# A change to a kernel

A Trainium2 kernel in raw Bass for eight cores. Each change is traced through the code before it is run; then its result is given, and at the end why.

## The inputs

From the reference program:

~~~python
kernel_name = 'mk_adaln_d1_jaxref_r8_7ec6e3'
~~~

The reference program's inputs, by name, type and shape, before any split over the cores:

~~~text
L0_attn_hidden_states: float32 [4, 1024, 256]
L0_attn_W_qkv: float32 [256, 8192]
L0_attn_W_z: float32 [256, 4096]
L0_attn_W_b: float32 [256, 32]
L0_attn_W_a: float32 [256, 32]
L0_attn_conv_w: float32 [8192, 4]
L0_attn_conv_b: float32 [8192]
L0_attn_dt_bias: float32 [32]
L0_attn_A_log: float32 [32]
L0_attn_norm_gamma: float32 [128]
L0_attn_W_out: float32 [4096, 256]
L0_ffn_w_gate_up: float32 [2048, 256]
L0_ffn_w_down: float32 [256, 1024]
L0_c: float32 [4, 256]
L0_wmod: float32 [256, 1536]
~~~

## The kernel

This version passes the check below. Parts that the changes do not touch are left out, as marked.

~~~python
from contextlib import ExitStack
from typing import NamedTuple
import numpy as np
import concourse.bass as bass
from concourse import mybir
F32 = mybir.dt.float32
BF16 = mybir.dt.bfloat16
ALU = mybir.AluOpType
ACT = mybir.ActivationFunctionType
CORES = 8
P = 128
BATCH, SEQ, D = 4, 1024, 256
KH, VH = 16, 32
C = 128
NC = 4
TOK = C * NC
HALVES = SEQ // TOK
NCC = HALVES * NC
KD = D // P
KEY_DIM = KH * P
CONV_K = 4
TAIL = CONV_K - 1
INTER = 1024
NI = INTER // P
NU = 2 * NC
BL = 32
NBL = C // BL
SB = 16
NSB = C // SB
SOLVE_OPS = 2 * (SB - 1)
# ... lines 31 to 36 stand in the diff
VEC = (0, 1, 3, 4)
ITEMS = HALVES * KH
POOL_SETUP = 16
WC = KD * 2 * P + 2 * D
class Item(NamedTuple):
    n: int
    @property
    def full(self):
        return self.n % HALVES == 1
    @property
    def f(self):
        return self.n // HALVES
    @property
    def k(self):
        return self.n // HALVES
    @property
    def p(self):
        return self.n % 2
    @property
    def w(self):
        return self.f % 2
    @property
    def r(self):
        return self.n % RING
    @property
    def l(self):
        return self.n % 3
    @property
    def m(self):
        return self.n // 2
    @property
    def half(self):
        return self.n % HALVES
    @property
    def first(self):
        return 0 if self.full else 1
    def before(self, of_prefix, of_full):
        return of_prefix * (self.n - self.f) + of_full * self.f
    def part(self, i):
        return self.before(3, 4) + i - self.first + 1
    def tap(self, i, j):
        return self.before(9, 12) + 3 * (i - self.first) + j
def adaln_block(nc, x, has_prefix, w_qkv, w_ba_in, w_c, conv_in, dt_bias, a_log, gamma, w_gu, w_down, cond, w_mod, out):
    ctx = ExitStack()
    def sb(name, shape, dt=F32):
        return ctx.enter_context(nc.sbuf_tensor(name, shape, dt))
    def sem(name):
        return ctx.enter_context(nc.semaphore(name))
    def need(eng, sem, value):
        if value > 0:
            eng.wait_ge(sem, value)
    with ctx:
        mask_incl = sb("mask_incl", [P, P])
        mask_after = sb("mask_after", [P, P])
        ident = sb("ident", [P, P])
# ... lines 92 to 97 left out
        conv_par = sb("conv_par", [P, KH, 4, 5])
        w_ba = sb("w_ba", [P, KD, 2 * VH])
        dt_b = sb("dt_b", [P, VH])
        neg_exp_a = sb("neg_exp_a", [P, VH])
# ... lines 102 to 107 left out
        ht = [sb(f"ht{t}", [P, KD, TOK]) for t in range(HALVES)]
        stats = sb("stats", [P, NCC + NC, 6])
        mean_var = sb("mean_var", [P, NCC + NC, 2])
        rstd = sb("rstd", [P, NCC + NC])
        table = sb("table", [P, 5, NCC, VH])
        states = sb("states", [P, KH, 2 * P])
        tails = sb("tails", [P, KH, 4, TAIL])
# ... lines 115 to 118 left out
        qt = [sb(f"qt{r}", [P, TOK]) for r in range(RING)]
        kt = [sb(f"kt{r}", [P, TOK]) for r in range(RING)]
        ktok = [sb(f"ktok{r}", [P, NC, P]) for r in range(RING)]
        pt = [sb(f"pt{r}", [P, NU, C]) for r in range(RING)]
        vs_all = sb("vs", [P, RING, NU, P])
        vs = [vs_all[:, r, :, :] for r in range(RING)]
        sca = [sb(f"sca{r}", [P, 8 * NC]) for r in range(RING)]
        lt = [sb(f"lt{l}", [P, NU, C]) for l in range(3)]
# ... lines 127 to 133 stand in the diff
        vt = sb("vt", [P, 2, TOK])
        ff_th = vt
        dec = sb("dec", [P, NU, C])
        kkm = sb("kkm", [P, NC, C])
        kqm = sb("kqm", [P, NC, C])
        ss = sb("ss", [P, 2 * NC])
        sums = sb("sums", [P, 2 * NC])
        rs = sb("rs", [P, 2 * NC])
        rk2 = sb("rk2", [P, 3 * NC])
        solve_tmp = sb("solve_tmp", [NU * NSB, SB * SB // 4 + SB])
        l_diag = sb("l_diag", [P, NU, C])
        t16t_diag = sb("t16t_diag", [P, NU, C])
# ... lines 146 to 157 left out
        sg = sb("sg", [P, NC, 2 * P])
        ob = sb("ob", [P, 2, 2 * P])
        ssq = sb("ssq", [P, 2, 2])
        rr = sb("rr", [P, 2, 2])
        gt = sb("gt", [P, 2, P])
        got = sb("got", [P, 2, P])
        def flat(t):
            return t[:, :, :].rearrange("p a b -> p (a b)")
# ... lines 166 to 172 stand in the diff
        wgu_t = flat(cv_th).rearrange("p (k o) -> p k o", k=KD)
        wd_t = flat(raw)[:, 0:NI * D].rearrange("p (i d) -> p i d", i=NI)
        cond_rows = tmpq
        gate_sign = flat(lt[2])[:, 0:2 * D].rearrange("p (g d) -> p g d", g=2)
        au, th_b = (flat(lt[2])[:, 512 + i * NCC * VH:512 + (i + 1) * NCC * VH].rearrange("p (c h) -> p c h", c=NCC)
                    for i in range(2))
        a_abs, a_exp = (flat(kqm)[:, i * NCC * VH:(i + 1) * NCC * VH].rearrange("p (c h) -> p c h", c=NCC) for i in range(2))
# ... lines 180 to 185 stand in the diff
        X, Q, V, J = R = [ctx.enter_context(nc.psum_tensor(name, [P, 512], F32)) for name in ("x_", "q_", "v_", "j_")]
        names = """pool_setup in_small in_cond in_wmod in_x0 in_x1 in_x1_again in_ffn in_conv scratch_zero bank_zero
# ... lines 188 to 196 stand in the diff
        t16_ready q0_done q0_ready t32_done t32_ready
        mdiag t64_diag q1_done q1_ready m12_done t21_done m12_ready t21_ready q2_done q2_ready m2_done minv_ready
        s_masked ks_done qs_done r_ready tq_ready w_done ue_ready u_ready su_done pu_done s_upd o_ready
        z_done z_ready sg_ready og_ready sq_acc rr_eps rr_ready gt_ready gtr_done got_ready y_done"""
        S = {n: sem(n) for n in names.split()}
        wa_in, wc_in = [S["wa0"], S["wa1"]], [S["wc0"], S["wc1"]]
        def slots(slot):
            def item(n):
                return Item(n) if 0 <= n < ITEMS else None
            for t in range(ITEMS + 5):
                slot(*(item(t - stage) for stage in range(6)))
        def full(item):
            return item is not None and item.full
        def unit(h, c):
            return h * NC + c
        def scalar_of(a, which, c, h):
            return table[:, which, a.half * NC + c, 2 * a.k + h:2 * a.k + h + 1]
        block = ctx.enter_context(nc.Block())
        @block.sync
        def _(sp):
# ... lines 217 to 224 left out
            sp.dma_start(dt_b[:, :], dt_bias.rearrange("(a h) -> a h", a=1).to_broadcast([P, VH])).then_inc(S["in_small"], 16)
            sp.dma_start(neg_exp_a[:, :], a_log.rearrange("(a h) -> a h", a=1).to_broadcast([P, VH])).then_inc(S["in_small"], 16)
            def load_wa(a):
                need(sp, S["proj_done"], (a.n - 1) * 4)
                sp.dma_start(wa[a.p][:, :, :], w_qkv[a.k]).then_inc(wa_in[a.p], 16)
            load_wa(Item(0))
            sp.dma_start(conv_par[:, :, :, :], conv_in).then_inc(S["in_conv"], 16)
            sp.wait_ge(S["pool_setup"], POOL_SETUP)
            sp.dma_start(t_scr, minv[0][0:NU * NBL, :, :].rearrange("p u i -> p (u i)")).then_inc(S["scratch_zero"], 16)
            sp.wait_ge(S["scratch_zero"], 16)
            def diagonal(b):
# ... lines 236 to 241 stand in the diff
                need(sp, S["lb_in"], n * 32)
                for b in range(NBL):
                    sp.dma_start(l_scr.rearrange("(u b) (j i) -> b j u i", b=NBL, i=BL)[b],
                                 lt[s.l][diagonal(b), :, diagonal(b)]).then_inc(S["lb_out"], 16)
                sp.wait_ge(S["lb_out"], (n + 1) * 16 * NBL)
                need(sp, S["solve_step"], (n - 1) * SOLVE_OPS)
                for half in range(2):
                    ps, hs = half_blocks(half)
                    sp.dma_start(blocks[s.p][ps, :].rearrange("u (j i) -> u j i", i=SB),
                                 l_scr.rearrange("u (j i) -> u j i", i=BL)[:, hs, hs]).then_inc(S["lb_in"], 16)
            def blocks_apart(v):
                need(sp, S["q0_done"], v.n)
                for b in range(NBL):
                    sp.dma_start(l_diag[diagonal(b), :, diagonal(b)], lt[v.l][diagonal(b), :, diagonal(b)]
                                 ).then_inc(S["ld_in"], 16)
            def solved_back(v):
# ... lines 258 to 261 left out
                for half in range(2):
                    ps, hs = half_blocks(half)
# ... lines 264 to 270 left out
                    sp.dma_start(t16t_diag[diagonal(b), :, diagonal(b)],
                                 t_scr.rearrange("(u b) (c i) -> b c u i", b=NBL, i=BL)[b]).then_inc(S["t16d_in"], 16)
            def load_wc(d):
                need(sp, S["y_done"], (d.f - 1) * NC)
                sp.dma_start(wc[d.w][:, :], w_c[d.k]).then_inc(wc_in[d.w], 16)
            def slot(a, s, v, d, c, o):
                if v is not None:
# ... lines 278 to 283 stand in the diff
                    load_wc(s)
                if a is not None:
                    blocks_out(a)
            slots(slot)
            sp.wait_ge(S["silu_done"], 7 * KH)
            sp.dma_start(wgu_t, w_gu).then_inc(S["in_ffn"], 16)
            sp.dma_start(wd_t, w_down).then_inc(S["in_ffn"], 16)
            sp.wait_ge(S["pu_done"], (KH - 1) * NC)
# ... lines 292 to 294 left out
        def _(pool):
# ... lines 296 to 302 left out
            setup(pool.memset(ident[:, :], 0.0))
            setup(pool.memset(ones[:, :], 1.0), True)
            setup(pool.affine_select(out=ident[:, :], in_=ident[:, :], compare_op=ALU.not_equal, fill=1.0,
                                     base=0, pattern=[[-1, P]], channel_multiplier=1))
            for m in (mask_incl, mask_after):
                setup(pool.memset(m[:, :], 1.0))
            setup(pool.memset(eye_blocks[:, :], 0.0), True)
            setup(pool.affine_select(out=mask_incl[:, :], in_=mask_incl[:, :], compare_op=ALU.is_ge, fill=0.0,
                                     base=0, pattern=[[1, P]], channel_multiplier=-1))
            setup(pool.affine_select(out=mask_after[:, :], in_=mask_after[:, :], compare_op=ALU.is_gt, fill=0.0,
# ... lines 313 to 327 left out
            for t in range(HALVES):
                deviations(t, t * NC, (t + 1) * NC)
            pool.wait_ge(S["thb_ready"], 1)
            pool.tensor_scalar(table[:, BETA, :, :], th_b[:, :, :], 0.5, 0.5, ALU.mult, ALU.add).then_inc(S["beta_ready"], 1)
            pool.wait_ge(S["beta_ready"], 1)
            pool.wait_ge(S["g_ready"], 1)
            pool.wait_ge(S["exp_ready"], 2)
            pool.wait_ge(S["in_small"], 16 * 5)
            def head(a):
                pool.wait_ge(S["conv_tap"], a.before(9, 12))
                if a.full:
                    pool.wait_ge(S["tail_saved"], a.k + 1)
# ... lines 340 to 352 stand in the diff
                                   ALU.mult, ALU.mult).then_inc(S["tail_saved"], 1)
            def key_scalars(s):
                n, r = s.n, s.r
                base = n * 8
                pool.wait_ge(S["ssk_ready"], n * NC + NC)
                need(pool, S["ue_ready"], (n - 3) * NU)
                if s.full:
# ... lines 360 to 373 left out
                cs = slice(s.half * NC, (s.half + 1) * NC)
                for h in range(2):
                    pool.tensor_tensor(sca[r][:, NAA + h * NC:NAA + (h + 1) * NC], rk2[:, 2 * NC:3 * NC],
                                       table[:, BETA, cs, 2 * s.k + h], ALU.mult).then_inc(S["sc_ready"], 1)
                pool.wait_ge(S["sc_ready"], n * 2 + 2)
                for h in range(2):
                    pool.tensor_tensor(sca[r][:, NAR + h * NC:NAR + (h + 1) * NC], sca[r][:, NAA + h * NC:NAA + (h + 1) * NC],
                                       table[:, EXP_REST, cs, 2 * s.k + h], ALU.mult).then_inc(S["scal_k"], 1)
            def query_scalars(s):
# ... lines 383 to 393 left out
                cs = slice(s.half * NC, (s.half + 1) * NC)
                for h in range(2):
                    pool.tensor_tensor(sca[r][:, EGQ + h * NC:EGQ + (h + 1) * NC], sca[r][:, RQ:RQ + NC],
                                       table[:, EXP_G, cs, 2 * s.k + h], ALU.mult).then_inc(S["scq_ready"], 1)
# ... lines 398 to 425 left out
                                       ).then_inc(S["gt_ready"], 1)
            def slot(a, s, v, d, c, o):
                if full(o):
                    step(o, 3)
                if a is not None:
                    head(a)
                if full(c):
# ... lines 433 to 439 stand in the diff
                    mask_state(c)
                if a is not None and not a.full:
                    save_tail(a)
                if full(c):
                    step(c, 1)
                if a is not None:
                    key_scalars(a)
# ... lines 447 to 453 left out
            deviations(HALVES, NCC, NCC + NC)
        @block.scalar
        def _(act):
# ... lines 457 to 459 left out
            act.activation(neg_exp_a[:, :], neg_exp_a[:, :], ACT.Exp).then_inc(S["a_decay"], 1)
            def modulate(t, dst, banks, v):
                act.wait_ge(S["mod_ready"], 3)
                for k in range(KD):
                    act.wait_ge(S["ht_psum"], t * KD + k + 1)
                    act.activation(dst[:, k, :], banks[k][:, :], ACT.Identity, bias=mod_t[:, v, k:k + 1],
                                   scale=mod_t[:, v + 1, k:k + 1]).then_inc(S["ht_ready"], 1)
            for t in range(HALVES):
                modulate(t, ht[t], R[2 * t:2 * t + 2], 0)
            ba = PB[0][:, :].rearrange("p (c h) -> p c h", c=NCC)
            act.wait_ge(S["ba_done"], 1)
            act.wait_ge(S["au_ready"], 1)
            act.activation(th_b[:, :, :], ba[:, :, 0:VH], ACT.Tanh, scale=0.5).then_inc(S["thb_ready"], 1)
            act.activation(a_abs, au[:, :, :], ACT.Abs).then_inc(S["abs_ready"], 1)
            act.wait_ge(S["abs_ready"], 1)
            act.activation(a_exp, a_abs, ACT.Exp, scale=-1.0).then_inc(S["aexp_ready"], 1)
# ... lines 476 to 478 left out
            act.wait_ge(S["cum_done"], 1)
            act.activation(table[:, EXP_G:EXP_ALL, :, :].rearrange("p e c h -> p (e c h)"), PB[1][:, :], ACT.Exp
                           ).then_inc(S["exp_ready"], 1)
            act.activation(table[:, EXP_ALL, :, :].rearrange("p c h -> p (c h)"), R[2][:, 0:NCC * VH], ACT.Exp
                           ).then_inc(S["exp_ready"], 1)
            act.wait_ge(S["in_conv"], 16)
            def evacuate(a, i):
                act.wait_ge(S["proj_done"], a.n * 4 + i + 1)
                if a.n > 0:
                    front = Item(a.n - 1)
                    act.wait_ge(S["silu_done"], front.part(max(i, front.first)))
                    if i == 0:
                        act.wait_ge(S["tail_saved"], a.n - a.f)
                if i < a.first:
                    act.activation(raw[:, i, TOK:TOK + TAIL], PB[i % 2][:, 0:TAIL], ACT.Copy).then_inc(S["raw_in"], 1)
                    return
# ... lines 495 to 506 stand in the diff
                act.wait_ge(S["conv_tap"], a.tap(i, 3))
                act.activation(th[:, i, :], cv[:, i, :], ACT.Tanh, scale=0.5).then_inc(S["th_ready"], 1)
            def k_rows(s):
                n = s.n
                act.wait_ge(S["kt_done"], n + 1)
                need(act, S["su_done"], (n - 3) * NC)
                act.activation(ktok[s.r][:, :, :], PB[1][:, :].rearrange("p (c i) -> p c i", c=NC), ACT.Copy
# ... lines 514 to 520 left out
            def k_products(s):
                act.wait_ge(S["kk_done"], s.n + 1)
                need(act, S["lt_ready"], s.n * NU)
                act.activation(kkm[:, :, :], PB[0][:, :].rearrange("p (c i) -> p c i", c=NC), ACT.Copy
                               ).then_inc(S["kkm_ready"], 1)
            def q_sums(s):
                act.wait_ge(S["qt_done"], s.f + 1)
                need(act, S["scal_q"], s.f * 3)
                for c in range(NC):
                    act.activation(squares[:, :, :], PB[0][:, c * P:(c + 1) * P].rearrange("p (a b) -> p a b", a=NC), ACT.Square,
                                   accum_out=sums[:, c:c + 1]).then_inc(S["ssq_ready"], 1)
                    act.wait_ge(S["ssq_ready"], s.f * NC + c + 1)
            def v_rows(s, h):
# ... lines 534 to 537 left out
                for c in range(NC):
                    act.activation(vs[r][:, unit(h, c), :], PB[h][:, c * P:(c + 1) * P], ACT.Copy,
                                   scale=sca[r][:, NK + c:NK + c + 1]).then_inc(S["vs_ready"], 1)
            def blocks_of(bank, rows=slice(0, P)):
                return bank[rows, 0:NU * BL].rearrange("p (u i) -> p u i", u=NU)
            def joined32(d):
                act.wait_ge(S["t32_done"], d.n + 1)
                need(act, S["q1_done"], d.n)
                act.activation(t32[:, :, :], blocks_of(J), ACT.Copy).then_inc(S["t32_ready"], 1)
# ... lines 547 to 552 left out
            def coupling32(d):
                act.wait_ge(S["q1_done"], d.n + 1)
                need(act, S["t21_done"], d.n)
                act.activation(q1s[:, :, :], blocks_of(J), ACT.Copy).then_inc(S["q1_ready"], 1)
            def joined64(d):
                act.wait_ge(S["m12_done"], d.n + 1)
                for b in range(2):
                    lo, mid = 64 * b, 64 * b + BL
                    act.activation(minv[d.p][lo:mid, :, mid:mid + BL], blocks_of(J, slice(lo, mid)), ACT.Copy
                                   ).then_inc(S["m12_ready"], 1)
            def lower64(d):
                act.wait_ge(S["t21_done"], d.n + 1)
                act.activation(t64[BL:64, :, 0:BL], blocks_of(J, slice(BL, 64)), ACT.Copy).then_inc(S["t21_ready"], 1)
            def couplings64(d):
                act.wait_ge(S["q2_done"], d.n + 1)
                act.activation(q2s[64:P, :, :], J[64:P, :].rearrange("p (u i) -> p u i", u=NU), ACT.Copy
                               ).then_inc(S["q2_ready"], 1)
            def joined128(d):
                act.wait_ge(S["m2_done"], d.n + 1)
                act.activation(minv[d.p][0:64, :, 64:P], J[0:64, :].rearrange("p (u i) -> p u i", u=NU), ACT.Copy
# ... lines 573 to 586 left out
            def new_values(c, j):
# ... lines 588 to 591 left out
                for h in range(2):
                    e = NAR + h * NC + j
                    act.activation(us_end[:, h, :], X[:, (2 + h) * P:(3 + h) * P], ACT.Copy, scale=sca[c.r][:, e:e + 1]
                                   ).then_inc(S["ue_ready"], 1)
                if c.full:
                    need(act, S["pu_done"], c.f * NC + j)
                    for h in range(2):
                        e = NAA + h * NC + j
                        act.activation(us[:, h, :], X[:, (2 + h) * P:(3 + h) * P], ACT.Copy, scale=sca[c.r][:, e:e + 1]
# ... lines 601 to 613 left out
            def slot(a, s, v, d, c, o):
# ... lines 615 to 633 left out
                    lower64(d)
                if c is not None:
                    new_values(c, 3)
                if full(c):
                    decayed_q(c, 3)
                if a is not None:
                    tanh(a, 1)
                if d is not None:
# ... lines 642 to 653 stand in the diff
                    flush(o, 3)
                if full(c):
                    flush(c, 0)
                    square_sums(c, 2)
                if a is not None:
                    k_products(a)
                if d is not None:
                    new_values(d, 0)
# ... lines 662 to 688 left out
            modulate(HALVES, ht[1], R[0:2], 2)
            for i in range(NI):
                bank = PB[0] if i % 2 == 0 else R[2]
# ... lines 692 to 697 left out
        def _(dve):
            def layernorm(src, dst, t):
# ... lines 700 to 706 left out
                for c in range(NC):
                    e = t * NC + c
                    dve.tensor_scalar(dst[:, c, :], src[:, c, :], mean_var[:, e, 0:1], rstd[:, e:e + 1], ALU.subtract, ALU.mult
# ... lines 710 to 721 left out
            for t, (name, src) in enumerate((("in_x0", xp), ("in_x1", xt))):
                dve.wait_ge(S[name], 16)
                layernorm(src, hn[t], t)
# ... lines 725 to 732 left out
            ba = PB[0][:, :].rearrange("p (c h) -> p c h", c=NCC)
            dve.wait_ge(S["ba_done"], 1)
            dve.tensor_tensor(au[:, :, :], ba[:, :, VH:2 * VH], dt_b[:, :].unsqueeze(1).to_broadcast([P, NCC, VH]), ALU.add
                              ).then_inc(S["au_ready"], 1)
            dve.wait_ge(S["aln_ready"], 1)
            dve.wait_ge(S["au_ready"], 1)
            dve.scalar_tensor_tensor(out=au[:, :, :], in0=au[:, :, :], scalar=0.0, in1=a_ln,
                                     op0=ALU.max, op1=ALU.add).then_inc(S["g_mul"], 1)
            dve.wait_ge(S["g_mul"], 1)
# ... lines 742 to 747 stand in the diff
            dve.wait_ge(S["gate_step"], 1)
            dve.tensor_scalar(gate_sign[:, :, :], gate_sign[:, :, :], -1.0, None, ALU.add).then_inc(S["gate_step"], 1)
            dve.wait_ge(S["gate_step"], 2)
            dve.tensor_tensor(gate_b[:, :, :], rows, gate_sign[:, :, :], ALU.mult).then_inc(S["gate_step"], 1)
            dve.wait_ge(S["gate_step"], 3)
            dve.scalar_tensor_tensor(out=gate_b[:, :, :], in0=gate_b[:, :, :], scalar=GATE_MIN, in1=gate_sign[:, :, :],
                                     op0=ALU.max, op1=ALU.mult).then_inc(S["gate_step"], 1)
            dve.tensor_reduce(out=ident_bl[:, :], in_=ident[:, :].rearrange("p (b c) -> p c b", c=BL), op=ALU.add,
                              axis=mybir.AxisListType.X).then_inc(S["eye_ready"], 1)
            dve.wait_ge(S["eye_ready"], 1)
            dve.tensor_copy(q0s[:, :, :], ident_bl[:, :].unsqueeze(1).to_broadcast([P, NU, BL])).then_inc(S["eye_ready"], 1)
            dve.tensor_reduce(out=second_half[:, :], in_=ident_bl[:, SB:BL], op=ALU.add, axis=mybir.AxisListType.X
# ... lines 760 to 763 left out
            def taps(a, lo, hi):
                for step in range(max(lo, 3 * a.first), hi):
                    i, j = step // TAIL, step % TAIL + 1
                    if j == 1:
                        dve.wait_ge(S["raw_in"], a.n * 4 + i + 1)
                        dve.wait_ge(S["conv_start"], a.part(i))
                        dve.wait_ge(S["head_ready"], a.n + 1)
                    else:
                        dve.wait_ge(S["conv_tap"], a.tap(i, j - 1))
                    dve.scalar_tensor_tensor(out=cv[:, i, :], in0=raw[:, i, TAIL - j:TAIL - j + TOK],
                                             scalar=conv_par[:, a.k, i, j:j + 1], in1=cv[:, i, :], op0=ALU.mult, op1=ALU.add
                                             ).then_inc(S["conv_tap"], 1)
            def silu(s, i):
# ... lines 777 to 786 left out
                dve.wait_ge(S["th_ready"], s.part(i))
                dve.scalar_tensor_tensor(out=dst, in0=th[:, i, :], scalar=1.0, in1=cv[:, i, :],
                                         op0=ALU.add, op1=ALU.mult).then_inc(S["silu_done"], 1)
            def mask_kq(s):
                dve.wait_ge(S["kq_done"], s.f + 1)
                dve.tensor_tensor(kqm[:, :, :], PB[1][:, :].rearrange("p (c i) -> p c i", c=NC),
                                  mask_incl[:, :].unsqueeze(1).to_broadcast([P, NC, C]), ALU.mult).then_inc(S["kqm_ready"], 1)
            def systems(s, h):
# ... lines 795 to 801 stand in the diff
                    u, e = unit(h, c), NAA + h * NC + c
                    dve.scalar_tensor_tensor(out=lt[s.l][:, u, :], in0=kkm[:, c, :], scalar=sca[s.r][:, e:e + 1],
                                             in1=dec[:, u, :], op0=ALU.mult, op1=ALU.mult).then_inc(S["lt_ready"], 1)
            def products(s, h):
                dve.wait_ge(S["kqm_ready"], s.f + 1)
                need(dve, S["pu_done"], (s.f - 1) * NC)
                us_ = slice(h * NC, (h + 1) * NC)
                dve.tensor_tensor(pt[s.r][:, us_, :], kqm[:, :, :], dec[:, us_, :], ALU.mult).then_inc(S["pt_ready"], 1)
            def solve(v, lo, hi):
# ... lines 811 to 817 left out
                for e in range(lo, hi):
                    j = e // 2
                    rows, cols = SB - 1 - j, j + 1
                    need(dve, S["solve_step"], base + e)
                    prod = solve_tmp[:, 0:rows * cols].rearrange("p (c i) -> p c i", i=rows)
                    if e % 2 == 0:
                        coef = block[:, j * SB + j + 1:(j + 1) * SB].unsqueeze(1).to_broadcast([NU * NSB, cols, rows])
                        row = inv[:, 0:cols, j:j + 1].to_broadcast([NU * NSB, cols, rows])
                        dve.tensor_tensor(prod, coef, row, ALU.mult).then_inc(S["solve_step"], 1)
                    else:
                        rest = inv[:, 0:cols, j + 1:SB]
# ... lines 829 to 834 left out
            def couplings16(d):
                dve.wait_ge(S["q0_done"], d.n + 1)
                dve.scalar_tensor_tensor(out=q0s[:, :, 0:SB], in0=J[:, 0:NU * SB].rearrange("p (u i) -> p u i", u=NU),
                                         scalar=second_half[:, 0:1],
                                         in1=ident_bl[:, 0:SB].unsqueeze(1).to_broadcast([P, NU, SB]), op0=ALU.mult, op1=ALU.add
                                         ).then_inc(S["q0_ready"], 1)
            def turned32(d):
                dve.wait_ge(S["t32_ready"], d.n + 1)
                need(dve, S["w_done"], (d.n - 1) * NC)
                for b in range(NBL):
                    blk = slice(b * BL, (b + 1) * BL)
                    dve.transpose(minv[d.p][blk, :, blk], J[blk, 0:NU * BL].rearrange("p (u i) -> p u i", u=NU)
                                  ).then_inc(S["mdiag"], 1)
            def right_side(c, j, h):
# ... lines 849 to 852 left out
                dve.scalar_tensor_tensor(out=rn[:, h, :], in0=X[:, h * P:(h + 1) * P],
                                         scalar=scalar_of(c, EXP_G, j, h), in1=vs[c.r][:, unit(h, j), :],
                                         op0=ALU.mult, op1=ALU.subtract).then_inc(S["r_ready"], 1)
            def state(c, j):
                dve.wait_ge(S["su_done"], c.n * NC + j + 1)
                for h in range(2):
                    st = states[:, c.k, h * P:(h + 1) * P]
                    dve.scalar_tensor_tensor(out=st, in0=st, scalar=scalar_of(c, EXP_ALL, j, h),
                                             in1=X[:, h * P:(h + 1) * P], op0=ALU.mult, op1=ALU.add
# ... lines 862 to 985 left out
            def gated_add(dst, src, banks, gate, half_sem, done_sem):
                for i in range(2):
                    dve.tensor_tensor(y_tmp[:, 2 * i:2 * i + 2, :], banks[i][:, :].rearrange("p (c d) -> p c d", c=2),
                                      gate_b[:, gate, :].unsqueeze(1).to_broadcast([P, 2, D]), ALU.mult).then_inc(half_sem, 1)
# ... lines 990 to 992 left out
            dve.wait_ge(S["y_done"], KH * NC)
# ... lines 994 to 997 left out
            layernorm(x1, hn[0], HALVES)
            for i in range(NI):
                gate, up = (PB[0], PB[1]) if i % 2 == 0 else (R[2], R[3])
# ... lines 1001 to 1011 left out
        def _(pe):
            mm = pe.matmul
            def to_channels(t, src, banks):
                pe.wait_ge(S["hn_ready"], t * NC + NC)
                for k in range(KD):
                    for c in range(NC):
                        last = pe.transpose(banks[k][:, c * P:(c + 1) * P], src[:, c, k * P:(k + 1) * P], ident[:, :])
                    last.then_inc(S["ht_psum"], 1)
# ... lines 1020 to 1022 left out
            for i, v in enumerate(VEC):
                for hh in range(KD):
                    o = i * KD + hh
                    for k in range(KD):
                        last = mm(Y[0][:, o:o + 1], w_mods[:, k, v * D + hh * P:v * D + (hh + 1) * P], cond_silu[:, k:k + 1],
                                  start=(k == 0), stop=(k == KD - 1))
            last.then_inc(S["mod_done"], 1)
            to_channels(0, hn[0], R[0:2])
            pe.wait_ge(S["rows_ready"], KD)
            for i, v in enumerate((2, 5)):
                for k in range(KD):
                    last = mm(Y[1][:, i * D:(i + 1) * D], cond_rows[:, k, :], w_mods[:, k, v * D:(v + 1) * D],
                              start=(k == 0), stop=(k == KD - 1))
            last.then_inc(S["gates_done"], 1)
            to_channels(1, hn[1], R[2:4])
            pe.wait_ge(S["in_small"], 16 * 5)
            for t in range(HALVES):
                pe.wait_ge(S["ht_ready"], (t + 1) * KD)
                for c in range(NC):
                    o = (t * NC + c) * 2 * VH
                    for k in range(KD):
                        last = mm(PB[0][:, o:o + 2 * VH], ht[t][:, k, c * C:(c + 1) * C], w_ba[:, k, :],
                                  start=(k == 0), stop=(k == KD - 1))
            last.then_inc(S["ba_done"], 1)
            pe.wait_ge(S["g_ready"], 1)
            g_all = table[:, G_, :, :].rearrange("p c h -> p (c h)")
            for i, (m, o) in enumerate(((mask_incl, PB[1][:, 0:NCC * VH]), (mask_after, PB[1][:, NCC * VH:2 * NCC * VH]),
# ... lines 1050 to 1055 stand in the diff
            for y in Y:
                for g in range(2):
                    last = mm(y[:, g * D:(g + 1) * D], zeros[:, 0:P], zeros, start=True, stop=True, skip_group_check=True)
# ... lines 1059 to 1064 stand in the diff
                    if i == 0:
                        pe.wait_ge(wa_in[a.p], (a.m + 1) * 16)
                    if i < 2:
                        need(pe, S["vs_ready"], a.n * NU)
                    elif i - 2 < a.first:
                        pe.wait_ge(S["raw_in"], a.n * 4 + i - 1)
                    else:
                        pe.wait_ge(S["conv_start"], a.part(i - 2))
                last = mm(PB[i % 2][:, 0:tokens.stop - tokens.start], wa[a.p][:, k, i * P:(i + 1) * P], ht[a.half][:, k, tokens],
# ... lines 1074 to 1087 stand in the diff
                last.then_inc(S["kt_done"], 1)
# ... lines 1089 to 1095 stand in the diff
                    pe.wait_ge(S["silu_done"], s.part(1))
                for c in range(NC):
                    cs = slice(c * C, (c + 1) * C)
                    last = mm(PB[i][:, cs], kt[s.r][:, cs], rhs[:, cs], start=True, stop=True)
                last.then_inc(done, 1)
            def q_rows(s):
                pe.wait_ge(S["kkm_ready"], s.n + 1)
                pe.wait_ge(S["silu_done"], s.part(1))
                for c in range(NC):
                    last = pe.transpose(PB[0][:, c * P:(c + 1) * P], qt[s.r][:, c * C:(c + 1) * C], ident[:, :])
                last.then_inc(S["qt_done"], 1)
            def v_rows(s, h):
# ... lines 1108 to 1117 left out
                pe.wait_ge(S["silu_done"], s.part(2 + h))
                for c in range(NC):
                    last = pe.transpose(PB[h][:, c * P:(c + 1) * P], vt[:, h, c * C:(c + 1) * C], ident[:, :])
                last.then_inc(S["v_tr"], 1)
            def z_rows(c, i):
# ... lines 1123 to 1129 left out
                for j in (2 * i, 2 * i + 1):
                    for k in range(KD):
                        last = mm(V[:, j % 2 * 2 * P:(j % 2 + 1) * 2 * P], ht[1][:, k, j * C:(j + 1) * C], wz[c.w][:, k, :],
                                  start=(k == 0), stop=(k == KD - 1))
                last.then_inc(S["z_done"], 1)
            def to_value_channels(c, j):
# ... lines 1136 to 1140 left out
                for h in range(2):
                    last = pe.transpose(V[:, h * P:(h + 1) * P], gt[:, h, :], ident[:, :])
                last.then_inc(S["gtr_done"], 1)
            def project_out(c, j):
                pe.wait_ge(S["got_ready"], c.f * NC + j + 1)
                for h in range(2):
                    last = mm(Y[j // 2][:, j % 2 * D:(j % 2 + 1) * D], got[:, h, :], wo[c.w][:, h, :], start=False, stop=False,
                              skip_group_check=True)
                last.then_inc(S["y_done"], 1)
            def join16(d):
# ... lines 1151 to 1154 left out
                for u in range(NU):
                    last = mm(J[:, u * SB:(u + 1) * SB], l_diag[:, u, :], t16[:, u, 0:SB], start=True, stop=True)
                last.then_inc(S["q0_done"], 1)
            def make32(d):
# ... lines 1159 to 1161 left out
                for u in range(NU):
                    last = mm(J[:, u * BL:(u + 1) * BL], t16t_diag[:, u, :], q0s[:, u, :], start=True, stop=True)
                last.then_inc(S["t32_done"], 1)
            def join32(d):
                n = d.n
                pe.wait_ge(S["mdiag"], n * NBL + NBL)
                for u in range(NU):
                    for b in range(2):
                        lo, mid, hi = 64 * b, 64 * b + BL, 64 * b + 64
                        last = mm(J[mid:hi, u * BL:(u + 1) * BL], lt[d.l][lo:mid, u, mid:hi], t32[lo:mid, u, :],
                                  start=True, stop=True)
                last.then_inc(S["q1_done"], 1)
            def make64(d):
                n, minv_d = d.n, minv[d.p]
                pe.wait_ge(S["q1_ready"], n + 1)
                for u in range(NU):
                    for b in range(2):
                        lo, mid, hi = 64 * b, 64 * b + BL, 64 * b + 64
                        last = mm(J[lo:mid, u * BL:(u + 1) * BL], q1s[mid:hi, u, :], minv_d[mid:hi, u, mid:hi],
                                  start=True, stop=True)
                last.then_inc(S["m12_done"], 1)
                for u in range(NU):
                    last = mm(J[BL:64, u * BL:(u + 1) * BL], minv_d[BL:64, u, BL:64], q1s[BL:64, u, :], start=True, stop=True)
                last.then_inc(S["t21_done"], 1)
            def join64(d):
# ... lines 1187 to 1190 left out
                for u in range(NU):
                    last = mm(J[64:P, u * 64:(u + 1) * 64], lt[d.l][0:64, u, 64:P], t64[:, u, :], start=True, stop=True)
                last.then_inc(S["q2_done"], 1)
            def make128(d):
                n = d.n
                pe.wait_ge(S["q2_ready"], n + 1)
                for u in range(NU):
                    last = mm(J[0:64, u * 64:(u + 1) * 64], q2s[64:P, u, :], minv[d.p][64:P, u, 64:P], start=True, stop=True)
                last.then_inc(S["m2_done"], 1)
            def states_in(c, j):
                n = c.n
                cs = slice(j * C, (j + 1) * C)
# ... lines 1203 to 1207 left out
                mm(X[:, 0:2 * P], kt[c.r][:, cs], states[:, c.k, :], start=True, stop=True).then_inc(S["ks_done"], 1)
                if c.full:
                    need(pe, S["o_ready"], c.f * NC + j)
                    mm(Q[:, 0:2 * P], qt[c.r][:, cs], states[:, c.k, :], start=True, stop=True).then_inc(S["qs_done"], 1)
            def w_rows(c, j):
                n = c.n
                pe.wait_ge(S["r_ready"], n * NU + 2 * j + 2)
                for h in range(2):
                    last = mm(X[:, (2 + h) * P:(3 + h) * P], minv[c.p][:, unit(h, j), :], rn[:, h, :], start=True, stop=True)
                last.then_inc(S["w_done"], 1)
            def chunk_out(c, j):
# ... lines 1219 to 1222 left out
                mm(X[:, 0:2 * P], ktok[c.r][:, j, :], us_end[:, :, :].rearrange("p h i -> p (h i)"), start=True, stop=True
                   ).then_inc(S["su_done"], 1)
                if c.full:
                    pe.wait_ge(S["pt_ready"], c.f * 2 + 2)
                    pe.wait_ge(S["tq_ready"], c.f * NU + 2 * j + 2)
                    for h in range(2):
                        last = mm(Q[:, (2 + h) * P:(3 + h) * P], pt[c.r][:, unit(h, j), :], us[:, h, :], start=True, stop=True)
# ... lines 1230 to 1234 left out
            def slot(a, s, v, d, c, o):
# ... lines 1236 to 1252 left out
                    make64(d)
                if full(o):
                    to_value_channels(o, 3)
                if c is not None:
                    w_rows(c, 3)
                if a is not None:
                    parts(a, 3)
                if d is not None:
# ... lines 1261 to 1274 stand in the diff
                    states_in(d, 0)
                if a is not None:
                    gram(a, 0)
                    k_rows(a)
                if d is not None:
                    w_rows(d, 0)
                if full(c):
# ... lines 1282 to 1315 left out
            to_channels(HALVES, hn[0], R[0:2])
            pe.wait_ge(S["ht_ready"], (HALVES + 1) * KD)
            pe.wait_ge(S["in_ffn"], 32)
            for i in range(NI):
                pair = (PB[0], PB[1]) if i % 2 == 0 else (R[2], R[3])
                need(pe, S["ff_ready"], i - 1)
                for bank, o, done in ((pair[0], i, S["gate_done"]), (pair[1], NI + i, S["up_done"])):
                    for k in range(KD):
                        last = mm(bank[:, :], wgu_t[:, k, o * P:(o + 1) * P], ht[1][:, k, :], start=(k == 0), stop=(k == KD - 1))
                    last.then_inc(done, 1)
            pe.wait_ge(S["ff_ready"], NI)
            for c in range(NC):
                for i in range(NI):
                    last = mm(R[c // 2][:, c % 2 * D:(c % 2 + 1) * D], ff[:, i, c * C:(c + 1) * C], wd_t[:, i, :],
# ... lines 1330 to 1332 left out
def build_program():
    nc = bass.Bass("TRN2", target_bir_lowering=False)
    def given(name, shape):
        return nc.dram_tensor(name, shape, F32, kind="ExternalInput").ap()
    adaln_block(
        nc,
        x=given("x", [HALVES, P, NC, D]),
        has_prefix=given("has_prefix", [P, 1]),
        w_qkv=given("w_qkv", [KH, P, KD, 4 * P]),
        w_ba_in=given("w_ba_in", [P, KD, 2 * VH]),
        w_c=given("w_c", [KH, P, WC]),
        conv_in=given("conv_in", [P, KH, 4, 5]),
        dt_bias=given("dt_bias", [VH]),
        a_log=given("a_log", [VH]),
# ... lines 1347 to 1351 left out
        out=nc.dram_tensor("out", [P, NC, D], F32, kind="ExternalOutput").ap(),
    )
    return nc
def by_head(parts, axis):
# ... lines 1356 to 1358 left out
    q, k = (t.reshape(*shape, KH, 1, P, *rest) for t in (q, k))
    v = v.reshape(*shape, KH, 2, P, *rest)
    return np.concatenate((q, k, v), axis=axis + 1)
def kernel(L0_attn_hidden_states, L0_attn_W_qkv, L0_attn_W_z, L0_attn_W_b, L0_attn_W_a, L0_attn_conv_w,
# ... lines 1363 to 1367 left out
    w_qkv = qkv.reshape(KD, P, KH, 4 * P).transpose(2, 1, 0, 3)
    w_z = np.asarray(L0_attn_W_z).reshape(KD, P, KH, 2 * P).transpose(2, 1, 0, 3).reshape(KH, P, KD * 2 * P)
    w_o = np.asarray(L0_attn_W_out).reshape(KH, 2, P, D).transpose(0, 2, 1, 3).reshape(KH, P, 2 * D)
# ... lines 1371 to 1373 left out
    shared = {
        "w_qkv": w_qkv,
        "w_ba_in": w_ba.reshape(KD, P, 2 * VH).transpose(1, 0, 2),
# ... lines 1377 to 1387 left out
    for core in range(CORES):
        b, half = divmod(core, HALVES)
        halves = x[b].reshape(HALVES, NC, P, D).transpose(0, 2, 1, 3)
        prefix = halves[0] if half else np.zeros_like(halves[0])
        in_maps.append({
            **shared,
            "x": np.ascontiguousarray(np.stack((prefix, halves[half]))),
            "has_prefix": np.full((P, 1), half, np.float32),
# ... lines 1396 to 1399 left out
    for core in range(CORES):
        b, half = divmod(core, HALVES)
        out[b, half * TOK:(half + 1) * TOK] = res.results[core]["out"].transpose(1, 0, 2).reshape(TOK, D)
    return out
~~~

## The check

Each version is built for the chip and then run in the instruction-level simulator with its race detector on. The run must end, and the outputs must be finite and agree with the reference within bounds. A version can fail by a data race, a semaphore race, a deadlock, NaN or inf, wrong values, a read of memory that it has not written, or a refusal by the build. The simulator fills memory that was never written with NaN and refuses most reads of bytes that still belong to an earlier tile.

## Change 1, to the kernel above

~~~diff
--- before.py
+++ after.py
@@ -31,6 +31,7 @@
 EPS_NORM = 1e-6
 EPS_LN = 1e-5
 GATE_MIN = 0.25
+LOG_MIN = -1e30
 BETA, G_, EXP_G, EXP_REST, EXP_ALL = range(5)
 RQ, NK, NAA, EGQ, NAR = 0, NC, 2 * NC, 4 * NC, 6 * NC
 RING = 4
@@ -127,7 +128,8 @@
         blocks = [sb(f"blocks{p}", [NU * NSB, SB * SB]) for p in range(2)]
         tinv = [sb(f"tinv{p}", [NU * NSB, SB * SB]) for p in range(2)]
         minv = [sb(f"minv{p}", [P, NU, C]) for p in range(2)]
-        gm = sb("gm", [P, NU, C])
+        gm = [sb(f"gm{p}", [P, NU, C]) for p in range(2)]
+        g_rows = sb("g_rows", [P, HALVES, C])
         raw = sb("raw", [P, 4, TAIL + TOK])
         cv_th = sb("cv_th", [P, 8, TOK])
         cv, th = cv_th[:, 0:4, :], cv_th[:, 4:8, :]
@@ -166,7 +168,7 @@
         xp, xt = (flat(b).rearrange("p (c d) -> p c d", c=NC) for b in pt[0:2])
         ff_g = flat(pt[2]).rearrange("p (a t) -> p a t", a=2)
         w_mods = vs_all[:, 0:3, :, :].rearrange("p r u i -> p (r u i)").rearrange("p (k n) -> p k n", k=KD)
-        hn = [flat(b).rearrange("p (c d) -> p c d", c=NC) for b in (gm, lt[1])]
+        hn = [flat(b).rearrange("p (c d) -> p c d", c=NC) for b in (gm[0], lt[1])]
         x1 = flat(dec).rearrange("p (c d) -> p c d", c=NC)
         y_tmp = flat(pt[3]).rearrange("p (c d) -> p c d", c=NC)
         ff = vs_all[:, :, :, :].rearrange("p r u i -> p (r u i)").rearrange("p (i t) -> p i t", i=NI)
@@ -180,6 +182,7 @@
         a_ln = flat(kkm)[:, 0:NCC * VH].rearrange("p (c h) -> p c h", c=NCC)
         zeros = flat(us_end)
         l_scr = nc.dram_tensor("l_scratch", [NU * NBL, BL * BL], F32, kind="Internal").ap()
+        g_scr = nc.dram_tensor("g_scratch", [HALVES * KH, NU * C], F32, kind="Internal").ap()
         t_scr = nc.dram_tensor("t_scratch", [NU * NBL, BL * BL], F32, kind="Internal").ap()
         Y = [ctx.enter_context(nc.psum_tensor(f"y{i}", [P, 512], F32)) for i in range(2)]
         PB = [ctx.enter_context(nc.psum_tensor(f"pb{i}", [P, 512], F32)) for i in range(2)]
@@ -188,9 +191,10 @@
         cond_tanh a_decay neg_a silu_half cond_ready rows_ready mod_done gates_done mod_ready gate_step eye_ready y_zero
         ln_stats ln_eps ln_rstd hn_ready ht_psum ht_ready ba_done au_ready thb_ready abs_ready aexp_ready
         aln_ready g_ready g_mul cum_done exp_ready beta_ready
+        cum_rows rows_copied cum_cols cum_ready rows_out rows_in gm_sub
         x1_half x1_ready gate_done up_done th_ff ff_half ff_ready down_done down_half out_ready out_stored
         wa0 wa1 wc0 wc1
-        head_ready gm_ready proj_done raw_in conv_start conv_tap tail_saved d_done d_ready
+        head_ready gm_ready proj_done raw_in conv_start conv_tap tail_saved d_ready
         th_ready silu_done kk_done kq_done kkm_ready kqm_ready qt_done ssq_ready ssk_ready
         scal_k scal_q sc_ready scq_ready kt_done ktok_ready v_tr vs_ready lt_ready pt_ready
         lb_out lb_in ld_in tb_init solve_step tb_out t16_in t16d_in
@@ -236,6 +240,19 @@
                 return slice(b * BL, (b + 1) * BL)
             def half_blocks(half):
                 return slice(half * NU * NBL, (half + 1) * NU * NBL), slice(half * SB, (half + 1) * SB)
+            for t in range(HALVES):
+                sp.wait_ge(S["rows_copied"], 1)
+                for c in range(NC):
+                    sp.dma_start(g_scr[t * KH:(t + 1) * KH, :].rearrange("k (h c i) -> c (k h) i", h=2, c=NC)[c],
+                                 g_rows[c * VH:(c + 1) * VH, t, :]).then_inc(S["rows_out"], 16)
+            sp.wait_ge(S["rows_out"], HALVES * NC * 16)
+            sp.wait_ge(S["ht_psum"], HALVES * KD)
+            def load_rows(a):
+                need(sp, S["d_ready"], a.n - 1)
+                row = a.half * KH + a.k
+                sp.dma_start(gm[a.p][:, :, :].rearrange("p u i -> p (u i)"),
+                             g_scr[row:row + 1, :].to_broadcast([P, NU * C])).then_inc(S["rows_in"], 16)
+            load_rows(Item(0))
             def blocks_out(s):
                 n = s.n
                 sp.wait_ge(S["lt_ready"], n * NU + NU)
@@ -278,6 +295,7 @@
                     solved_back(v)
                 if a is not None and a.n + 1 < ITEMS:
                     load_wa(Item(a.n + 1))
+                    load_rows(Item(a.n + 1))
                 if s is not None:
                     blocks_apart(s)
                 if full(s):
@@ -340,13 +358,16 @@
                     pool.tensor_copy(raw[:, :, 0:TAIL], tails[:, a.k, :, :]).then_inc(S["head_ready"], 1)
                 else:
                     pool.memset(raw[:, :, 0:TAIL], 0.0).then_inc(S["head_ready"], 1)
-            def masked_g(a):
-                need(pool, S["ht_psum"], 2 * KD)
-                need(pool, S["d_done"], a.n * 2)
-                for h in range(2):
-                    for c in range(NC):
-                        pool.tensor_scalar(gm[:, unit(h, c), :], mask_incl[:, :], scalar_of(a, G_, c, h), 1.0,
-                                           ALU.mult, ALU.mult).then_inc(S["gm_ready"], 1)
+            def log_decays(a):
+                rows = gm[a.p][:, :, :].rearrange("p (h c) i -> p h c i", h=2)
+                cols = table[:, G_, a.half * NC:(a.half + 1) * NC, 2 * a.k:2 * a.k + 2].rearrange("p c h -> p h c")
+                pool.wait_ge(S["rows_in"], a.n * 16 + 16)
+                pool.wait_ge(S["cum_ready"], 1)
+                pool.tensor_tensor(rows, rows, cols.unsqueeze(3).to_broadcast([P, 2, NC, C]), ALU.subtract
+                                   ).then_inc(S["gm_sub"], 1)
+                pool.wait_ge(S["gm_sub"], a.n + 1)
+                pool.tensor_scalar(gm[a.p][:, :, :], gm[a.p][:, :, :], 0.0, LOG_MIN, ALU.min, ALU.max
+                                   ).then_inc(S["gm_ready"], 1)
             def save_tail(a):
                 pool.wait_ge(S["raw_in"], a.n * 4 + 4)
                 pool.tensor_scalar(tails[:, a.k, :, :], raw[:, :, TOK:TOK + TAIL], prefix_flag[:, 0:1], 1.0,
@@ -433,7 +454,7 @@
                     step(c, 0)
                     gates(c, 1)
                 if a is not None:
-                    masked_g(a)
+                    log_decays(a)
                 if s is not None:
                     start_solver(s)
                 if c is not None and not c.full:
@@ -495,12 +516,11 @@
                 act.activation(raw[:, i, TAIL:TAIL + TOK], PB[i % 2][:, :], ACT.Copy).then_inc(S["raw_in"], 1)
                 act.activation(cv[:, i, :], PB[i % 2][:, :], ACT.Identity, bias=conv_par[:, a.k, i, 4:5],
                                scale=conv_par[:, a.k, i, 0:1]).then_inc(S["conv_start"], 1)
-            def decay(a, h):
-                act.wait_ge(S["d_done"], a.n * 2 + h + 1)
+            def decay(a):
+                act.wait_ge(S["gm_ready"], a.n + 1)
                 need(act, S["lt_ready"], a.n * NU)
                 need(act, S["pt_ready"], a.f * 2)
-                act.activation(dec[:, h * NC:(h + 1) * NC, :], PB[h][:, :].rearrange("p (c i) -> p c i", c=NC), ACT.Exp
-                               ).then_inc(S["d_ready"], 1)
+                act.activation(dec[:, :, :], gm[a.p][:, :, :], ACT.Exp).then_inc(S["d_ready"], 1)
             def tanh(a, i):
                 if i < a.first:
                     return
@@ -642,12 +662,11 @@
                     couplings64(d)
                 if a is not None:
                     evacuate(a, 3)
-                    decay(a, 0)
                 if d is not None:
                     joined128(d)
                 if a is not None:
                     tanh(a, 2)
-                    decay(a, 1)
+                    decay(a)
                 if full(d):
                     decayed_q(d, 0)
                 if full(o):
@@ -742,6 +761,11 @@
             dve.wait_ge(S["neg_a"], 1)
             dve.tensor_tensor(table[:, G_, :, :], au[:, :, :], neg_exp_a[:, :].unsqueeze(1).to_broadcast([P, NCC, VH]),
                               ALU.mult).then_inc(S["g_ready"], 1)
+            dve.wait_ge(S["cum_rows"], 1)
+            dve.tensor_copy(g_rows[:, :, :].rearrange("p t i -> p (t i)"), X[:, 0:HALVES * C]).then_inc(S["rows_copied"], 1)
+            dve.wait_ge(S["cum_done"], 1)
+            dve.wait_ge(S["cum_cols"], 1)
+            dve.tensor_copy(table[:, G_, :, :].rearrange("p c h -> p (c h)"), J[:, 0:NCC * VH]).then_inc(S["cum_ready"], 1)
             dve.wait_ge(S["gates_done"], 1)
             rows = Y[1][:, :].rearrange("p (g d) -> p g d", g=2)
             dve.tensor_scalar(gate_sign[:, :, :], rows, 0.0, 2.0, ALU.is_ge, ALU.mult).then_inc(S["gate_step"], 1)
@@ -795,7 +819,7 @@
                 n = s.n
                 if h == 0:
                     need(dve, S["q2_done"], n - 2)
-                    dve.wait_ge(S["d_ready"], n * 2 + 2)
+                    dve.wait_ge(S["d_ready"], n + 1)
                     dve.wait_ge(S["sc_ready"], n * 2 + 2)
                     dve.wait_ge(S["kkm_ready"], n + 1)
                 for c in range(NC):
@@ -1050,6 +1074,14 @@
                                         (ones, R[2][:, 0:NCC * VH]))):
                 last = mm(o, m[:, :], g_all, start=True, stop=True)
             last.then_inc(S["cum_done"], 1)
+            for t in range(HALVES):
+                last = mm(X[:, t * C:(t + 1) * C], table[:, G_, t * NC:(t + 1) * NC, :].rearrange("p c h -> p (c h)"),
+                          mask_incl[:, :], start=True, stop=True)
+            last.then_inc(S["cum_rows"], 1)
+            pe.wait_ge(S["rows_copied"], 1)
+            for t in range(HALVES):
+                last = pe.transpose(J[:, t * P:(t + 1) * P], g_rows[:, t, :], ident[:, :])
+            last.then_inc(S["cum_cols"], 1)
             pe.wait_ge(S["gate_step"], 3)
             pe.wait_ge(S["mod_ready"], 1)
             pe.wait_ge(S["bank_zero"], 1)
@@ -1059,6 +1091,7 @@
             last.then_inc(S["y_zero"], 1)
             pe.wait_ge(S["thb_ready"], 1)
             pe.wait_ge(S["exp_ready"], 2)
+            pe.wait_ge(S["cum_ready"], 1)
             def project(a, i, k):
                 tokens = slice(0, TOK) if i >= a.first else slice(TOK - TAIL, TOK)
                 if k == 0:
@@ -1074,14 +1107,9 @@
                           start=(k == 0), stop=(k == KD - 1))
                 if k == KD - 1:
                     last.then_inc(S["proj_done"], 1)
-            def decay(a, h):
-                pe.wait_ge(S["gm_ready"], a.n * NU + NU)
-                pe.wait_ge(S["conv_start"], a.part(2 + h))
-                mm(PB[h][:, :], mask_after[:, :], gm[:, h * NC:(h + 1) * NC, :].rearrange("p c i -> p (c i)"),
-                   start=True, stop=True).then_inc(S["d_done"], 1)
             def k_rows(s):
                 n = s.n
-                pe.wait_ge(S["d_ready"], n * 2 + 2)
+                pe.wait_ge(S["conv_start"], s.part(3))
                 pe.wait_ge(S["silu_done"], s.part(1) if not s.full else s.part(0))
                 for c in range(NC):
                     last = pe.transpose(PB[1][:, c * P:(c + 1) * P], kt[s.r][:, c * C:(c + 1) * C], ident[:, :])
@@ -1089,7 +1117,7 @@
             def gram(s, i):
                 rhs, done = ((kt[s.r], S["kk_done"]), (qt[s.r], S["kq_done"]))[i]
                 if i == 0:
-                    pe.wait_ge(S["d_ready"], s.n * 2 + 1)
+                    pe.wait_ge(S["conv_start"], s.part(2))
                     pe.wait_ge(S["silu_done"], s.part(1) if not s.full else s.part(0))
                 else:
                     pe.wait_ge(S["ktok_ready"], s.n + 1)
@@ -1261,14 +1289,10 @@
                     join64(d)
                 if c is not None:
                     chunk_out(c, 3)
-                if a is not None:
-                    decay(a, 0)
                 if d is not None:
                     make128(d)
                 if full(o):
                     project_out(o, 2)
-                if a is not None:
-                    decay(a, 1)
                 if full(c):
                     to_value_channels(c, 0)
                 if d is not None:
~~~

### Trace

1. The diff, hunk by hunk.
- `LOG_MIN` is added.
- `gm` becomes two buffers of [128, 8, 128]; `g_rows` [128, 2, 128] is added. `hn[0]` now aliases `gm[0]`.
- `g_scr` is a DRAM scratch of [32, 1024].
- Semaphores `cum_rows rows_copied cum_cols cum_ready rows_out rows_in gm_sub` are added and `d_done` is removed.
- SP writes `g_rows` to `g_scr`, then `load_rows` broadcasts one row into `gm[a.p]`, once before the slots and once per slot for the next item.
- Pool: `masked_g` becomes `log_decays`.
- ACT: `decay` becomes one Exp out of `gm`; `d_ready` now counts 1 per item.
- DVE: copies X to `g_rows`, J to `table[:, G_]`; `systems` waits `d_ready` n + 1.
- PE: two row-cumsum matmuls into X, two transposes into J, a wait on `cum_ready`; `decay` goes; `k_rows` and `gram` wait `conv_start`.

2. Arithmetic of the new rows. The stationary operand is `table[:, G_, t*NC:(t+1)*NC, :]`, [128 tokens, 128 (c h)]; the moving one is `mask_incl`, which is 1 where i >= m. X[(c h), i] is thus the cumulative sum through token i. The transpose gives J[i, t*128 + c*32 + head], and the copy puts it at table chunk t*4 + c. The layouts agree.

3. DRAM layout. `"k (h c i) -> c (k h) i"`: k steps 1024 and h steps 512 with count 2, so (k h) merges into 32 rows of step 512. Source partitions c*32 + 2k + h match. Row `a.half * KH + a.k` then holds (h c i), the order of `unit(h, c)`.

4. Does the clamp preserve the old decay? The old product summed m > p and m <= i, giving cum_i − cum_p for i > p and 0 otherwise. The new value is cum_i − cum_p, and `ALU.min` with 0 turns the nonnegative lower part into 0. Both give exp = 1 there. `LOG_MIN` only bounds the low side. The operands of Pool are SBUF tensors, `cols` broadcast along i, so no PSUM reaches GpSimd.

5. Banks X and J at setup. Earlier readers are ACT's `modulate` calls on R[0:2] and R[2:4]. PE waited `ht_ready` (t+1)*KD = 4 before the last ba matmuls, so both are finished. DVE reads X after `cum_rows`; PE moves to J after `rows_copied`. DVE reads J after `cum_cols`, and PE waits `cum_ready` before `project`, hence before any loop write to J or X. ACT's exps are on PB[1] and R[2], other banks. No collision here.

6. Overwriting `table[:, G_]` while PE still reads it? DVE waits `cum_rows`, `cum_done` and `cum_cols` first, which covers all those matmuls.

7. Setup cycle? PE needs `g_ready`, DVE supplies it before `cum_rows`; PE then needs `rows_copied`, which DVE gives after `cum_rows`; `gate_step` comes after `cum_ready` on DVE and is waited by PE after `cum_cols`. The order is acyclic.

8. `hn[0]` against `load_rows(Item(0))`: SP waits `ht_psum` HALVES*KD = 4, so the transposes of `hn[0]` are complete before the DMA writes `gm[0]`. The final `layernorm(x1, hn[0], ...)` follows `y_done` KH*NC, long after the last Exp.

9. Removed PE waits. `decay(a, h)` wrote PB[h] after `conv_start` part(2+h), and `d_ready` covered its evacuation. Now `gram` 0 on PB[0] waits part(2) and `k_rows` on PB[1] waits part(3). ACT increments `conv_start` after `raw_in` from the same bank, but ACT is a strict FIFO and both reads precede that point; the bank is free.

10. Reuse of `gm`. `load_rows(a)` needs `d_ready` >= a.n − 1, which means item a.n − 2, the prior user of `gm[a.p]`, has been read by Exp. For n = 2 it needs 1, for n = 31 it needs 30. Data reuse closes. In the slot for a, SP's `load_rows` waits only for decay of a − 1, so no cycle arises from it.

11. Counting `rows_in`. Every `load_rows` increments the one semaphore by 16, whichever buffer it fills, and Pool waits `a.n * 16 + 16`. Can the load of n + 1 be in flight with the load of n? First trip: `load_rows(Item(0))` is issued; then slot 0 has only `a`, so SP runs `load_wa(Item(1))`, whose need is `proj_done` 0 and is skipped, and `load_rows(Item(1))`, whose need is `d_ready` 0 and is skipped. Nothing waits for load 0 between them.

12. Both DMAs are therefore open on `rows_in` when Pool waits for 16. The Trainium skill on DMA says a DMA's engines finish independently, each adding one, and that with two DMAs sharing a semaphore the later one's early increments can fill the count of the earlier. So 16 may be made of, say, 10 from load 0 and 6 from load 1, while parts of `gm[0]` have not landed. Being on one SP queue does not order completions, by the same page.

13. Does a later trip close it? In slot n + 1 SP issues `load_rows(n + 2)` needing `d_ready` n + 1, i.e. decay of item n. `blocks_out(n)` before it waits `lt_ready` n*8 + 8, again only item n. Load n + 1 is covered by neither, but `blocks_out(n)` also waits `lb_out` for the full count of its own DMAs, issued on SP's queue after load n + 1. At n = 30 Pool waits 496 and load 31 needs only `d_ready` 30, but the `lb_out` wait of `blocks_out(29)` comes between loads 30 and 31, so the gap is certain only between loads 0 and 1. Only item 31, the last, has no successor.

14. Comparison with neighbours: `wa_in` and `wc_in` have one semaphore per parity for exactly this pattern of double loading; `rows_out` is safe because its only wait is for the whole 128. `rows_in` is the exception.

15. Space: the growth is 4 KiB + 1 KiB per partition; the declarations left out prevent a total.

16. Weighing. The value path, banks, buffer reuse and setup order hold. The ambiguous wait on `rows_in` exists on the first item on every schedule, since no instruction orders load 1 after load 0's completion. The possible stale read of `gm[0]` by Pool is a consequence of the same wait. The forecast is a semaphore race reported on `rows_in`, with a data race on `gm` as the lesser alternative.

Verdict before the run: it fails with a semaphore race (chance of passing: 9 in 100).

### Result

The version failed with a semaphore race.

~~~text
SemaphoreRace: Pool (I-1160) waits for semaphore $145 rows_in >= 16, which can be met by SP (I-72) (incremented it to 16) and also by SP (I-74) (incremented it to 32): on hardware the wait may pass after either.
~~~

## Trying a fix

Steps 11 and 12 found this: Pool's wait for `rows_in` >= 16 is item 0's; SP (I-72) is `load_rows(Item(0))`, reaching 16, and SP (I-74) is `load_rows(Item(1))`, reaching 32. A semaphore per parity, as `wa_in` has, leaves each wait one load.

~~~diff
--- before.py
+++ after.py
@@ -192,5 +192,5 @@
         ln_stats ln_eps ln_rstd hn_ready ht_psum ht_ready ba_done au_ready thb_ready abs_ready aexp_ready
         aln_ready g_ready g_mul cum_done exp_ready beta_ready
-        cum_rows rows_copied cum_cols cum_ready rows_out rows_in gm_sub
+        cum_rows rows_copied cum_cols cum_ready rows_out rows_in0 rows_in1 gm_sub
         x1_half x1_ready gate_done up_done th_ff ff_half ff_ready down_done down_half out_ready out_stored
         wa0 wa1 wc0 wc1
@@ -205,4 +205,5 @@
         S = {n: sem(n) for n in names.split()}
         wa_in, wc_in = [S["wa0"], S["wa1"]], [S["wc0"], S["wc1"]]
+        rows_in = [S["rows_in0"], S["rows_in1"]]
         def slots(slot):
             def item(n):
@@ -252,5 +253,5 @@
                 row = a.half * KH + a.k
                 sp.dma_start(gm[a.p][:, :, :].rearrange("p u i -> p (u i)"),
-                             g_scr[row:row + 1, :].to_broadcast([P, NU * C])).then_inc(S["rows_in"], 16)
+                             g_scr[row:row + 1, :].to_broadcast([P, NU * C])).then_inc(rows_in[a.p], 16)
             load_rows(Item(0))
             def blocks_out(s):
@@ -362,5 +363,5 @@
                 rows = gm[a.p][:, :, :].rearrange("p (h c) i -> p h c i", h=2)
                 cols = table[:, G_, a.half * NC:(a.half + 1) * NC, 2 * a.k:2 * a.k + 2].rearrange("p c h -> p h c")
-                pool.wait_ge(S["rows_in"], a.n * 16 + 16)
+                pool.wait_ge(rows_in[a.p], (a.m + 1) * 16)
                 pool.wait_ge(S["cum_ready"], 1)
                 pool.tensor_tensor(rows, rows, cols.unsqueeze(3).to_broadcast([P, 2, NC, C]), ALU.subtract
~~~

Loads n and n + 2 share a parity, and load n + 2 needs `d_ready` n + 1, given by the Exp of item n after Pool's wait. Counts run to 256 on each semaphore. One more semaphore is used and no wait is added, so no cycle arises. The remaining risk is a data race hidden behind the first message, since removed `d_ready` waits in PE may have ordered accesses in lines left out. Chance of passing: 81 in 100.

The patched version passed the check.

The run confirms that one semaphore per parity removes the reported race and that no data race was hidden behind it; it was not run on a chip. The patch cures the fault: each wait now counts loads into its own buffer. It adds no wait and gives up only one more semaphore, keeping both buffers and the early load. The printed lines show no other place to mend.

## Why change 1 failed

A wait for a DMA's count is sound against a later DMA's increment only if that increment is ordered after the wait, or after the increments that the wait counted. Load 1 is ordered after neither. Before the change no DMA touched `gm` inside the loop: Pool filled it in `masked_g`, behind `d_done`.

A chip would be exposed too: the Trainium skill on DMA says two DMAs in flight on one semaphore can fill each other's count, measured as stale partitions. Pool could then subtract from rows of `gm[0]` that have not landed.

The trace in hindsight. The forecast before the run was right. Steps 11 and 12 decided it, and they hold.

Step 4 rests on lines that are left out. Its condition m > p for the old product rests on the pattern given to `mask_after`, which is not printed. It also speaks of the "nonnegative lower part": for i < p, cum_i − cum_p is nonnegative only because the log decays that `table[:, G_]` first holds are nonpositive. That sign rests on `neg_a`, whose producer is left out.

The patched version keeps the same values, banks, setup order and `gm` reuse, so its pass supports the trace on those points, for the simulator only.

To carry over. When a change prefetches into two buffers by DMA, check that the next load on the same semaphore is ordered after the consumer's wait for the previous load, or after that load's completion. A semaphore per buffer achieves this when the guard on reusing the buffer covers that wait, as `d_ready` does here. While two loads are in flight on one semaphore, its count does not identify which load finished.
